# Reordering of work around the hand-over from the edge phase to the expert FFN: maximum and guard, row adds, feature copies and weight splits

A Trainium2 kernel in raw Bass, reviewed for correctness before it was run.

## The reference

~~~python
import numpy as np
import jax
import jax.numpy as jnp
def _softmax(x, axis=-1):
    return jax.nn.softmax(x, axis=axis)
def _gelu(x):
    return jax.nn.gelu(x, approximate=True)
def _silu(x):
    return jax.nn.silu(x)
def _sigmoid(x):
    return jax.nn.sigmoid(x)
def _layernorm(x, axis=-1, eps=1e-05):
    m = jnp.mean(x, axis=axis, keepdims=True)
    v = jnp.var(x, axis=axis, keepdims=True)
    return (x - m) / jnp.sqrt(v + eps)
def _scatter_add(tgt, idx, src, axis=0):
    return tgt.at[idx].add(src)
def _segment_sum(src, seg, n):
    return jax.ops.segment_sum(src, seg, n)
kernel_name = 'mk_gps_d1_gnn_r32_48c606'
def setup_inputs(seed: int=0):
    np.random.seed(seed)
    _w = jnp.asarray
    def _rec_inputs():
        import jax
        import jax.numpy as jnp
        _gk = jax.random.key(seed)
        x = -0.0003713 + 1 * jax.random.normal(jax.random.fold_in(_gk, 1), (3125, 256), jnp.float32)
        src = jax.random.randint(jax.random.fold_in(_gk, 2), (50000,), 0, 3125, jnp.int32)
        dst = jax.random.randint(jax.random.fold_in(_gk, 3), (50000,), 0, 3125, jnp.int32)
        _o = jnp.argsort(dst, stable=True)
        src = src[_o]
        dst = dst[_o]
        return (x, src, dst)
    x, src, dst = _rec_inputs()
    def _L0_gnn_setup():
        import jax, jax.numpy as jnp
        import numpy as np
        N = 50000
        E = 25000
        F_IN = 256
        K = 8
        F_OUT = 32
        NEG_SLOPE = 0.2
        key = jax.random.key(seed)
        k1, k2, k3, k4, k5, k6 = jax.random.split(key, 6)
        x = jax.random.normal(k1, (N, F_IN), dtype=jnp.float32)
        edge_index = jax.random.randint(k2, (2, E), 0, N, dtype=jnp.int64)
        W = jax.random.normal(k3, (F_IN, K * F_OUT), dtype=jnp.float32) * (2.0 / (F_IN + K * F_OUT)) ** 0.5
        b = jax.random.uniform(k4, (K * F_OUT,), dtype=jnp.float32)
        a_src = jax.random.normal(k5, (1, K, F_OUT), dtype=jnp.float32) * (2.0 / (K * F_OUT + 1)) ** 0.5
        a_trg = jax.random.normal(k6, (1, K, F_OUT), dtype=jnp.float32) * (2.0 / (K * F_OUT + 1)) ** 0.5
        return {'x': x, 'edge_index': edge_index, 'W': W, 'b': b, 'a_src': a_src, 'a_trg': a_trg}
    _L0_gnn_all = _L0_gnn_setup()
    _L0_gnn_in = {k: v for k, v in _L0_gnn_all.items() if k in ('W', 'b', 'a_src', 'a_trg')}
    del _L0_gnn_all
    def _L0_mix_setup():
        import jax, jax.numpy as jnp
        import numpy as np
        C_CURV = 1.0
        MIN_NORM = 1e-15
        BALL_EPS = 1e-05
        ATT_EPS = 1e-15
        DIM = 32
        def _norm(x):
            return jnp.clip(jnp.linalg.norm(x, axis=-1, keepdims=True), MIN_NORM)
        def proj(x, c):
            maxnorm = (1.0 - BALL_EPS) / jnp.sqrt(c)
            n = _norm(x)
            return jnp.where(n > maxnorm, x / n * maxnorm, x)
        def expmap0(u, c):
            sc = jnp.sqrt(c)
            n = _norm(u)
            return jnp.tanh(sc * n) * u / (sc * n)
        def logmap0(p, c):
            sc = jnp.sqrt(c)
            n = _norm(p)
            return jnp.arctanh(jnp.clip(sc * n, -1.0 + 1e-07, 1.0 - 1e-07)) * p / (sc * n)
        def mobius_add(x, y, c):
            x2 = jnp.sum(x * x, -1, keepdims=True)
            y2 = jnp.sum(y * y, -1, keepdims=True)
            xy = jnp.sum(x * y, -1, keepdims=True)
            num = (1 + 2 * c * xy + c * y2) * x + (1 - c * x2) * y
            den = 1 + 2 * c * xy + c * c * x2 * y2
            return num / jnp.clip(den, MIN_NORM)
        def conv1d(x, w, pad, groups=1):
            return jax.lax.conv_general_dilated(x, w, (1,), [(pad, pad)], dimension_numbers=('NCH', 'OIH', 'NCH'), feature_group_count=groups)
        def batchnorm(x, gamma, beta):
            mean = jnp.mean(x, axis=(0, 2), keepdims=True)
            var = jnp.var(x, axis=(0, 2), keepdims=True)
            xn = (x - mean) * jax.lax.rsqrt(var + 1e-05)
            return gamma[None, :, None] * xn + beta[None, :, None]
        def _reference_tuple_inner(x, w_qkv, bn_gamma, bn_beta, w_dw, w_pw, w_res, b_res):
            c = C_CURV
            h = logmap0(proj(x, c), c)
            h = jnp.transpose(h, (1, 2, 0))
            h = conv1d(h, w_qkv, pad=2)
            h = batchnorm(h, bn_gamma, bn_beta)
            h = jax.nn.relu(jnp.transpose(h, (2, 0, 1)))
            qkv = proj(expmap0(h, c), c)
            t = jnp.transpose(logmap0(proj(qkv, c), c), (1, 2, 0))
            s = conv1d(t, w_dw, pad=2, groups=t.shape[1])
            s = conv1d(s, w_pw, pad=0, groups=t.shape[1] // DIM)
            cat = jnp.concatenate([t, s], axis=1)
            ai = proj(expmap0(jnp.transpose(cat, (2, 0, 1)), c), c)
            t2 = logmap0(proj(ai, c), c)
            L, N, C2 = t2.shape
            g = C2 // (3 * DIM)
            qkv3 = jnp.transpose(t2, (1, 2, 0)).reshape(N, g, 3 * DIM, L)
            q, k, v = jnp.split(qkv3, 3, axis=2)
            q = jax.nn.relu(q)
            k = jax.nn.relu(k)
            vk = jnp.einsum('ngdl,ngel->ngde', v, k)
            out = jnp.einsum('ngde,ngdl->ngdl', vk, q)
            out = out / (jnp.sum(v, -1, keepdims=True) + ATT_EPS)
            out = jnp.transpose(out.reshape(N, g * DIM, L), (2, 0, 1))
            fx_h = proj(expmap0(out, c), c)
            ft = jnp.transpose(logmap0(proj(fx_h, c), c), (1, 2, 0))
            ft = conv1d(ft, w_res, pad=0) + b_res[None, :, None]
            fx = proj(expmap0(jnp.transpose(ft, (2, 0, 1)), c), c)
            residual = mobius_add(fx, x, c)
            return (fx, residual)
        key = jax.random.key(seed)
        ks = jax.random.split(key, 6)
        L, N, C, TD = (64, 16, 256, 256)
        x = jax.random.normal(ks[0], (L, N, C), jnp.float32) * 0.05
        w_qkv = jax.random.normal(ks[1], (3 * TD, C, 5), jnp.float32) / np.sqrt(C * 5)
        bn_gamma = jnp.ones((3 * TD,), jnp.float32)
        bn_beta = jnp.zeros((3 * TD,), jnp.float32)
        w_dw = jax.random.normal(ks[2], (3 * TD, 1, 5), jnp.float32) / np.sqrt(5.0)
        w_pw = jax.random.normal(ks[3], (3 * TD, DIM, 1), jnp.float32) / np.sqrt(DIM)
        w_res = jax.random.normal(ks[4], (C, 2 * TD, 1), jnp.float32) / np.sqrt(2 * TD)
        b_res = jnp.zeros((C,), jnp.float32)
        return {'x': x, 'w_qkv': w_qkv, 'bn_gamma': bn_gamma, 'bn_beta': bn_beta, 'w_dw': w_dw, 'w_pw': w_pw, 'w_res': w_res, 'b_res': b_res}
    _L0_mix_all = _L0_mix_setup()
    _L0_mix_in = {k: v for k, v in _L0_mix_all.items() if k in ('w_qkv', 'bn_gamma', 'bn_beta', 'w_dw', 'w_pw', 'w_res', 'b_res')}
    del _L0_mix_all
    def _L0_ffn_setup():
        import jax, jax.numpy as jnp
        import numpy as np
        BN_EPS = 0.001
        def _bn(h, g, b, m, v):
            return g * (h - m) * jax.lax.rsqrt(v + BN_EPS) + b
        key = jax.random.key(seed)
        ks = jax.random.split(key, 8)
        B, F, Df = (256, 64, 256)
        E, H, D = (8, 256, 256)
        s1 = 1.0 / np.sqrt(Df)
        s2 = 1.0 / np.sqrt(H)
        return {'x': jax.random.normal(ks[0], (B, F, Df), jnp.float32), 'Wr': jax.random.normal(ks[1], (Df, E), jnp.float32) * s1, 'br': jnp.zeros((E,), jnp.float32), 'W1': jax.random.normal(ks[2], (E, Df, H), jnp.float32) * s1, 'b1': jnp.zeros((E, H), jnp.float32), 'g1': jnp.ones((E, H), jnp.float32), 'be1': jnp.zeros((E, H), jnp.float32), 'm1': jnp.zeros((E, H), jnp.float32), 'v1': jnp.ones((E, H), jnp.float32), 'W2': jax.random.normal(ks[3], (E, H, H), jnp.float32) * s2, 'b2': jnp.zeros((E, H), jnp.float32), 'g2': jnp.ones((E, H), jnp.float32), 'be2': jnp.zeros((E, H), jnp.float32), 'm2': jnp.zeros((E, H), jnp.float32), 'v2': jnp.ones((E, H), jnp.float32), 'Wo': jax.random.normal(ks[4], (E, H, D), jnp.float32) * s2, 'bo': jnp.zeros((E, D), jnp.float32)}
    _L0_ffn_all = _L0_ffn_setup()
    _L0_ffn_in = {k: v for k, v in _L0_ffn_all.items() if k in ('Wr', 'br', 'W1', 'b1', 'g1', 'be1', 'm1', 'v1', 'W2', 'b2', 'g2', 'be2', 'm2', 'v2', 'Wo', 'bo')}
    del _L0_ffn_all
    return {'x': x, 'src': src, 'dst': dst, 'L0_gnn_W': _L0_gnn_in['W'], 'L0_gnn_b': _L0_gnn_in['b'], 'L0_gnn_a_src': _L0_gnn_in['a_src'], 'L0_gnn_a_trg': _L0_gnn_in['a_trg'], 'L0_mix_w_qkv': _L0_mix_in['w_qkv'], 'L0_mix_bn_gamma': _L0_mix_in['bn_gamma'], 'L0_mix_bn_beta': _L0_mix_in['bn_beta'], 'L0_mix_w_dw': _L0_mix_in['w_dw'], 'L0_mix_w_pw': _L0_mix_in['w_pw'], 'L0_mix_w_res': _L0_mix_in['w_res'], 'L0_mix_b_res': _L0_mix_in['b_res'], 'L0_ffn_Wr': _L0_ffn_in['Wr'], 'L0_ffn_br': _L0_ffn_in['br'], 'L0_ffn_W1': _L0_ffn_in['W1'], 'L0_ffn_b1': _L0_ffn_in['b1'], 'L0_ffn_g1': _L0_ffn_in['g1'], 'L0_ffn_be1': _L0_ffn_in['be1'], 'L0_ffn_m1': _L0_ffn_in['m1'], 'L0_ffn_v1': _L0_ffn_in['v1'], 'L0_ffn_W2': _L0_ffn_in['W2'], 'L0_ffn_b2': _L0_ffn_in['b2'], 'L0_ffn_g2': _L0_ffn_in['g2'], 'L0_ffn_be2': _L0_ffn_in['be2'], 'L0_ffn_m2': _L0_ffn_in['m2'], 'L0_ffn_v2': _L0_ffn_in['v2'], 'L0_ffn_Wo': _L0_ffn_in['Wo'], 'L0_ffn_bo': _L0_ffn_in['bo']}
def reference(x, src, dst, L0_gnn_W, L0_gnn_b, L0_gnn_a_src, L0_gnn_a_trg, L0_mix_w_qkv, L0_mix_bn_gamma, L0_mix_bn_beta, L0_mix_w_dw, L0_mix_w_pw, L0_mix_w_res, L0_mix_b_res, L0_ffn_Wr, L0_ffn_br, L0_ffn_W1, L0_ffn_b1, L0_ffn_g1, L0_ffn_be1, L0_ffn_m1, L0_ffn_v1, L0_ffn_W2, L0_ffn_b2, L0_ffn_g2, L0_ffn_be2, L0_ffn_m2, L0_ffn_v2, L0_ffn_Wo, L0_ffn_bo):
    import jax
    import jax.numpy as jnp
    def _L0_gnn_ref(x, edge_index, W, b, a_src, a_trg):
        import jax, jax.numpy as jnp
        import numpy as np
        N = 50000
        E = 25000
        F_IN = 256
        K = 8
        F_OUT = 32
        NEG_SLOPE = 0.2
        n = x.shape[0]
        loops = jnp.arange(n, dtype=edge_index.dtype)
        src = jnp.concatenate([edge_index[0], loops])
        trg = jnp.concatenate([edge_index[1], loops])
        h_prime = (x @ W + b).reshape(n, K, F_OUT)
        h_src = jnp.sum(h_prime * a_src, axis=2)
        h_trg = jnp.sum(h_prime * a_trg, axis=2)
        e = h_src[src] + h_trg[trg]
        e = jax.nn.leaky_relu(e, negative_slope=NEG_SLOPE)
        e = e - jnp.max(e)
        exp_e = jnp.exp(e)
        denom = jax.ops.segment_sum(exp_e, trg, num_segments=n)
        alpha = exp_e / (denom[trg] + 1e-10)
        msg = h_prime[src] * alpha[:, :, None]
        out = jax.ops.segment_sum(msg, trg, num_segments=n)
        return out.reshape(n, K * F_OUT)
    def _L0_mix_ref(x, w_qkv, bn_gamma, bn_beta, w_dw, w_pw, w_res, b_res):
        import jax, jax.numpy as jnp
        import numpy as np
        C_CURV = 1.0
        MIN_NORM = 1e-15
        BALL_EPS = 1e-05
        ATT_EPS = 1e-15
        DIM = 32
        def _norm(x):
            return jnp.clip(jnp.linalg.norm(x, axis=-1, keepdims=True), MIN_NORM)
        def proj(x, c):
            maxnorm = (1.0 - BALL_EPS) / jnp.sqrt(c)
            n = _norm(x)
            return jnp.where(n > maxnorm, x / n * maxnorm, x)
        def expmap0(u, c):
            sc = jnp.sqrt(c)
            n = _norm(u)
            return jnp.tanh(sc * n) * u / (sc * n)
        def logmap0(p, c):
            sc = jnp.sqrt(c)
            n = _norm(p)
            return jnp.arctanh(jnp.clip(sc * n, -1.0 + 1e-07, 1.0 - 1e-07)) * p / (sc * n)
        def mobius_add(x, y, c):
            x2 = jnp.sum(x * x, -1, keepdims=True)
            y2 = jnp.sum(y * y, -1, keepdims=True)
            xy = jnp.sum(x * y, -1, keepdims=True)
            num = (1 + 2 * c * xy + c * y2) * x + (1 - c * x2) * y
            den = 1 + 2 * c * xy + c * c * x2 * y2
            return num / jnp.clip(den, MIN_NORM)
        def conv1d(x, w, pad, groups=1):
            return jax.lax.conv_general_dilated(x, w, (1,), [(pad, pad)], dimension_numbers=('NCH', 'OIH', 'NCH'), feature_group_count=groups)
        def batchnorm(x, gamma, beta):
            mean = jnp.mean(x, axis=(0, 2), keepdims=True)
            var = jnp.var(x, axis=(0, 2), keepdims=True)
            xn = (x - mean) * jax.lax.rsqrt(var + 1e-05)
            return gamma[None, :, None] * xn + beta[None, :, None]
        def _reference_tuple_inner(x, w_qkv, bn_gamma, bn_beta, w_dw, w_pw, w_res, b_res):
            c = C_CURV
            h = logmap0(proj(x, c), c)
            h = jnp.transpose(h, (1, 2, 0))
            h = conv1d(h, w_qkv, pad=2)
            h = batchnorm(h, bn_gamma, bn_beta)
            h = jax.nn.relu(jnp.transpose(h, (2, 0, 1)))
            qkv = proj(expmap0(h, c), c)
            t = jnp.transpose(logmap0(proj(qkv, c), c), (1, 2, 0))
            s = conv1d(t, w_dw, pad=2, groups=t.shape[1])
            s = conv1d(s, w_pw, pad=0, groups=t.shape[1] // DIM)
            cat = jnp.concatenate([t, s], axis=1)
            ai = proj(expmap0(jnp.transpose(cat, (2, 0, 1)), c), c)
            t2 = logmap0(proj(ai, c), c)
            L, N, C2 = t2.shape
            g = C2 // (3 * DIM)
            qkv3 = jnp.transpose(t2, (1, 2, 0)).reshape(N, g, 3 * DIM, L)
            q, k, v = jnp.split(qkv3, 3, axis=2)
            q = jax.nn.relu(q)
            k = jax.nn.relu(k)
            vk = jnp.einsum('ngdl,ngel->ngde', v, k)
            out = jnp.einsum('ngde,ngdl->ngdl', vk, q)
            out = out / (jnp.sum(v, -1, keepdims=True) + ATT_EPS)
            out = jnp.transpose(out.reshape(N, g * DIM, L), (2, 0, 1))
            fx_h = proj(expmap0(out, c), c)
            ft = jnp.transpose(logmap0(proj(fx_h, c), c), (1, 2, 0))
            ft = conv1d(ft, w_res, pad=0) + b_res[None, :, None]
            fx = proj(expmap0(jnp.transpose(ft, (2, 0, 1)), c), c)
            residual = mobius_add(fx, x, c)
            return (fx, residual)
        return _reference_tuple_inner(x, w_qkv, bn_gamma, bn_beta, w_dw, w_pw, w_res, b_res)[0]
    def _L0_ffn_ref(x, Wr, br, W1, b1, g1, be1, m1, v1, W2, b2, g2, be2, m2, v2, Wo, bo):
        import jax, jax.numpy as jnp
        import numpy as np
        BN_EPS = 0.001
        def _bn(h, g, b, m, v):
            return g * (h - m) * jax.lax.rsqrt(v + BN_EPS) + b
        feat = jnp.mean(x, axis=0)
        w = jax.nn.softmax(feat @ Wr + br, axis=-1)
        h = jnp.einsum('bfd,edh->bfeh', x, W1) + b1
        h = jax.nn.relu(_bn(h, g1, be1, m1, v1))
        h = jnp.einsum('bfeh,ehk->bfek', h, W2) + b2
        h = jax.nn.relu(_bn(h, g2, be2, m2, v2))
        y = jnp.einsum('bfeh,ehd->bfed', h, Wo) + bo
        return jnp.einsum('bfed,fe->bfd', y, w)
    edge_index = jnp.stack([src, dst])
    xn = _layernorm(x, axis=-1)
    x = x + _L0_gnn_ref(xn, edge_index, L0_gnn_W, L0_gnn_b, L0_gnn_a_src, L0_gnn_a_trg) + _L0_mix_ref(xn[None], L0_mix_w_qkv, L0_mix_bn_gamma, L0_mix_bn_beta, L0_mix_w_dw, L0_mix_w_pw, L0_mix_w_res, L0_mix_b_res)[0]
    x = x + _L0_ffn_ref(_layernorm(x, axis=-1)[None], L0_ffn_Wr, L0_ffn_br, L0_ffn_W1, L0_ffn_b1, L0_ffn_g1, L0_ffn_be1, L0_ffn_m1, L0_ffn_v1, L0_ffn_W2, L0_ffn_b2, L0_ffn_g2, L0_ffn_be2, L0_ffn_m2, L0_ffn_v2, L0_ffn_Wo, L0_ffn_bo)[0]
    return x
_drawn_inputs = setup_inputs
def setup_inputs(seed=0):
    import zlib
    import numpy as np
    out = dict(_drawn_inputs(seed))
    spreads = {'L0_mix_bn_gamma': (1.0, 0.6),
     'L0_mix_bn_beta': (0.0, 0.562),
     'L0_mix_b_res': (0.0, 0.43),
     'L0_ffn_br': (0.0, 0.1),
     'L0_ffn_b1': (0.0, 0.381),
     'L0_ffn_g1': (1.0, 0.2),
     'L0_ffn_be1': (0.0, 0.376),
     'L0_ffn_m1': (0.0, 0.364),
     'L0_ffn_v1': (1.0, 0.6),
     'L0_ffn_b2': (0.0, 0.27),
     'L0_ffn_g2': (1.0, 0.2),
     'L0_ffn_be2': (0.0, 0.28),
     'L0_ffn_m2': (0.0, 0.28),
     'L0_ffn_v2': (1.0, 0.6),
     'L0_ffn_bo': (0.0, 0.1)}
    factors = {'L0_mix_w_dw': 8.0, 'L0_mix_w_pw': 8.0}
    for name, (base, spread) in spreads.items():
        noise = np.random.default_rng([zlib.crc32(name.encode()), seed]).standard_normal(out[name].shape)
        drawn = base * np.exp(spread * noise) if base else spread * noise
        out[name] = jnp.asarray(drawn.astype(out[name].dtype))
    for name, factor in factors.items():
        out[name] = (out[name] * factor).astype(out[name].dtype)
    return out
~~~

## The kernel before

This version passed the check below.

Parts that the change does not touch are left out, as marked.

~~~python
import itertools
import math
from contextlib import ExitStack
import numpy as np
import concourse.bass as bass
from concourse import mybir
F32 = mybir.dt.float32
F32R = mybir.dt.float32r
BF16 = mybir.dt.bfloat16
I32 = mybir.dt.int32
I16 = mybir.dt.int16
ALU = mybir.AluOpType
ACT = mybir.ActivationFunctionType
AX = mybir.AxisListType
P = 128
N = 3125
E = 50000
F = 256
KC = F // P
H = 8
DH = F // H
NT = -(-N // P)
LASTN = N - (NT - 1) * P
EVEN_ROWS = LASTN // 16 * 16
NPAD = NT * P
HW = F + 2 * H
ROW = F + H
XP = F + 2
C2 = 768
MC = C2 // P
OC = 512
NX = 8
LN_EPS, BN_EPS, FBN_EPS, ATT_EPS, GAT_EPS = 1e-5, 1e-5, 1e-3, 1e-15, 1e-10
MIN_NORM = 1e-15
MAXNORM = float(np.float32(1.0 - 1e-5))
ATANH_MAX = math.atanh(MAXNORM)
SLOPE = 0.2
EC = 12
EG = EC * P
NL = -(-E // EG)
LASTE = E - (NL - 1) * EG
REST, PART = divmod(LASTE, P)
LAST_CUT = 5
NG = NL + 1
CHUNKS = [EC] * (NL - 1) + [LAST_CUT, -(-LASTE // P) - LAST_CUT]
ROW_OF = list(range(NL)) + [NL - 1]
FROM = [0] * NL + [LAST_CUT]
TSHIFT = P.bit_length() - 1
PAD_DST = -1000000
SLOTS = 5
ROUNDS = 3 * -(-NT // 2)
EXPS = ROW
ROWC = 384
XT = 8
MIX0 = 2
CUT = 18
LEAD = 2
AHEAD = 8
ROW_PARTS = [(0, 8), (8, 16), (16, NT)]
TURNED = 8
WARM = 24
WARM_TOO = 10
LEADING = 2
STATS_AT = {3: 1, 10: 2}
ROOTS_AT = {5: 1, 12: 2}
TARGETS_IN = 20
PARTS = 3
XS = 4
FILL = [24, 28, 8, 54, 14]
BLOCKS = 7
BLOCK_TILES = [NT // BLOCKS + (i < NT % BLOCKS) for i in range(BLOCKS)]
FIRST_TILE = [sum(BLOCK_TILES[:b]) for b in range(BLOCKS)]
STEPS = [(e, i) for i in range(BLOCKS) for e in range(2)] + [(e, i) for e in range(2, NX) for i in range(BLOCKS)]
RAMP = 2 * BLOCKS
SHARE = RAMP + 1
FIRST_STEP = {e: STEPS.index((e, 0)) for e in range(NX)}
LAST_STEP = {e: STEPS.index((e, BLOCKS - 1)) for e in range(NX)}
SPLIT = {FIRST_STEP[e] - 2 + m: (e, m) for e in range(2, NX) for m in range(3)}
HALVES = [[(t, min(2, FIRST_TILE[b] + BLOCK_TILES[b] - t)) for t in range(FIRST_TILE[b], FIRST_TILE[b] + BLOCK_TILES[b], 2)]
          for b in range(BLOCKS)]
NA = 16
QUADS = [[[t for t in (start + q, start + 4 + q) if t < NT] for q in range(2)]
         for octet in range(0, NT, 8) for start in (octet, octet + 2) if start < NT]
QUADS = [[tiles for tiles in quad if tiles] for quad in QUADS]
SHARE_SUMS, SHARE_TILES = [0], [0]
# ... lines 86 to 88 left out
WIDE = SHARE + len(QUADS) + 1
PIECES = HALVES[0] + list(zip(FIRST_TILE[1:], BLOCK_TILES[1:]))
STRIP = 32
STRIPS = P // STRIP
TURNS = -(-NT // STRIPS)
MAXB = 512
# ... lines 95 to 97 left out
NARROW = len(STEPS) - 2
# ... lines 99 to 101 left out
PIECES_TO = [0]
# ... lines 103 to 116 left out
def program(nc, a, out):
    with ExitStack() as ctx:
        def sb(name, shape, dt=F32):
            return ctx.enter_context(nc.sbuf_tensor(name, shape, dt))
        def sem(name):
            return ctx.enter_context(nc.semaphore(name))
        table = nc.dram_tensor("projected_rows", [NPAD, ROW], F32, kind="Internal").ap()
        dst16 = nc.dram_tensor("targets16", [NL * EG], I16, kind="Internal").ap()
        bank = [ctx.enter_context(nc.psum_tensor(f"bank{i}", [P, 512], F32)) for i in range(8)]
        b_q, b_k, b_v, b_o, b_z, b_hte = bank[:6]
        b_seg = bank[6:8]
        with ExitStack() as late:
            def late_sb(name, columns_, dt=F32R):
                return late.enter_context(nc.sbuf_tensor(name, [P, columns_], dt))
# ... lines 131 to 145 left out
        FRH, FRL = (b[:, :].rearrange("p (k n) -> p k n", k=KC) for b in (frh_all, frl_all))
# ... lines 147 to 153 left out
        with ExitStack() as early_stack:
            def early_sb(name, columns_, dt=F32):
                return early_stack.enter_context(nc.sbuf_tensor(name, [P, columns_], dt))
# ... lines 157 to 161 left out
        FM = sb("feat_rows", [P, KC, NPAD])
        mixed = FM[:, :, :].rearrange("p c (t n) -> p t c n", n=P)
        ACC = sb("sums", [P, NT + 1, ROW])
        G = [sb(f"G{i}", [P, EC, ROW]) for i in range(SLOTS)]
# ... lines 166 to 169 left out
        U = sb("U", [P, 2, 3, OC])
# ... lines 171 to 174 left out
        TT = [b[:, 0:2 * MC * P].rearrange("p (c n) -> p c n", c=MC) for b in (tt_all, tt_odd)]
# ... lines 176 to 256 left out
        S = ohf[1][:, 0:2 * XP].rearrange("p (k n) -> p k n", k=KC)
# ... lines 258 to 319 left out
        def _(sp):
# ... lines 321 to 366 left out
            def rows_back(b):
# ... lines 368 to 371 left out
                if whole_ < BLOCK_TILES[b]:
                    sp.dma_start(xst[b % 2][0:LASTN, whole_, :], a["x"][(NT - 1) * P:N, :]).then_inc(x_back[b % 2], 16)
            for g in range(2, NG):
                if g == NT + MIX0 + 4:
                    sp.wait_ge(s["o_tr"], NT)
# ... lines 377 to 410 left out
        def _(pool):
# ... lines 412 to 427 left out
            def gather(grp):
# ... lines 429 to 434 left out
                for c in range(CHUNKS[grp]):
                    if settled and c == 5:
                        need(pool, s["hte_ready"], grp - LEAD + 2)
                    if settled and c == 9 and t < NT:
                        pool.wait_ge(s["u_mm"], 3 * t + 3)
                    g.indirect_dma_start(
# ... lines 441 to 446 left out
            pool.wait_ge(s["tout"], 16 * NT)
            for grp in range(NG):
                gather(grp)
            pool.wait_ge(s["r_mm"], NT)
            g.memset(bo_raw, 0.0).then_inc(s["bo_clear"], 1)
        @block.scalar
        def _(act):
            A = nc.scalar
# ... lines 455 to 552 left out
            def scaled(t):
                A.activation(mixed[:, t], mixed[:, t], ACT.Identity, scale=nd["ff"][:, t:t + 1]).then_inc(s["scaled"], 1)
            def split_weights(e, m):
                act.wait_ge(w_raw[e % 2], 48 * (e // 2 + 1))
                if e < 2:
                    act.wait_ge(s["g_free"], NG - 3)
                else:
                    done = LAST_STEP[e - 2] + 1
# ... lines 561 to 571 left out
            act.wait_ge(s["baff_ready"], 1)
            for g in range(NG):
                t = g - MIX0
                if 0 <= t - 1 < NT:
                    out_features(t - 1)
                if 0 <= t < NT:
                    squares(t)
                if 1 <= g < NG - 1:
                    exponentials(g + 1)
                if 0 <= t < NT:
# ... lines 582 to 615 left out
                if g == NT + MIX0 + 3:
                    for tt in range(FIRST_TILE[2], NT):
                        scaled(tt)
                if g == NG - 2:
                    for e in range(2):
                        for m in range(3):
                            split_weights(e, m)
            def rstd(i):
                first_, n = PIECES[i]
                act.wait_ge(s["rstd_in"], i + 1)
                cols = slice(first_, first_ + n)
                chain.link(A.activation(nd["t2"][:, cols], nd["t1"][:, cols], ACT.Ln))
                A.activation(nd["rstd"][:, cols], nd["t2"][:, cols], ACT.Exp, scale=-0.5).then_inc(s["rstd_out"], 1)
            def norm2(i):
                first_, n = PIECES[i]
                act.wait_ge(s["xs2_in"], i + 1)
                for t in range(first_, first_ + n):
                    A.activation(ACC[:, t, 0:F].rearrange("p (c n) -> p c n", c=KC), mixed[:, t], ACT.Identity,
                                 bias=nd["nb"][:, t:t + 1], scale=nd["rstd"][:, t:t + 1]).then_inc(s["xs2_ready"], 1)
            def features2(t, n, half):
                act.wait_ge(s["tr2_done"], t + n)
                A.copy(FRH[:, :, t * P:(t + n) * P].rearrange("p k (t n) -> p k t n", n=P),
                       bank[6 + half][:, 0:n * F].rearrange("p (t k n) -> p k t n", k=KC, n=P)).then_inc(s["frh_ready"], n)
            def scores_copied(b):
                act.wait_ge(s["lgt_mm"], b + 1)
                need(act, s["lg_mm"], b)
                A.copy(lgt[:, 0:BLOCK_TILES[b] * P], bank[6][0:2 * NX, 0:BLOCK_TILES[b] * P]).then_inc(s["lgt_in"], 1)
            def softmax(b):
                act.wait_ge(s["sm_in"], b + 1)
                tiles = slice(FIRST_TILE[b], FIRST_TILE[b] + BLOCK_TILES[b])
                A.activation(gate[:, tiles, :], gate[:, tiles, :], ACT.Exp).then_inc(s["sm_out"], 1)
            def hidden(n, layer):
                (e, b), par = STEPS[n], n % 2
                cols = columns(b)
                mm, done, hi, lo = (s[f"h{layer + 1}_{x}"] for x in ("mm", "r", "hi", "lo"))
                for m in range(KC):
                    act.wait_ge(mm, n * KC + m + 1)
                    if m == 0:
                        need(act, lo, n)
                    j = e * KC + m
                    A.activation(hid[layer][:, m, 0:cols], bank[2 * layer + m][:, 0:cols], ACT.Relu, bias=faff[:, 2 * layer + 1, j:j + 1],
                                 scale=faff[:, 2 * layer, j:j + 1]).then_inc(done, 1)
                if layer == 0:
                    if n == 1 or n % 2 and 4 < n < RAMP - 1:
                        features_of((n + 1) // 2)
                    need(act, s["h2_mm"], (n - 1) * KC)
                else:
                    need(act, s["y_mm"], PIECES_TO[max(n - 1, 0)])
                act.wait_ge(done, n * KC + KC)
                A.copy(hidh[layer][par][:, :, 0:cols], hid[layer][:, :, 0:cols]).then_inc(hi, 1)
            def features_of(b):
                for half, (t, n) in enumerate(HALVES[b]):
                    features2(t, n, half)
            rstd(0)
            norm2(0)
            rstd(1)
            features2(*HALVES[0][0], 0)
            norm2(1)
            features2(*HALVES[0][1], 1)
            hidden(0, 0)
            scores_copied(0)
            rstd(2)
            norm2(2)
            total = NX * BLOCKS
            for n in range(total):
                b, odd = divmod(n, 2)
                if not odd and 0 < b < BLOCKS - 1:
                    rstd(b + 2)
                    norm2(b + 2)
                if n == 2:
                    features_of(2)
                if n + 1 < total:
                    hidden(n + 1, 0)
                if odd and b + 1 < BLOCKS:
                    scores_copied(b + 1)
                if n in SPLIT:
                    split_weights(*SPLIT[n])
                if n == 0:
                    softmax(0)
                hidden(n, 1)
                if odd and b + 1 < BLOCKS:
                    softmax(b + 1)
                if n == SHARE - 2:
                    act.wait_ge(s["gates"], BLOCKS)
                    A.copy(g3[:, :, 0:NX].bitcast(F32R), gate[:, :, :])
                    A.copy(g3[:, :, 2 * NX:3 * NX].bitcast(F32R), gate[:, :, :])
                    act.wait_ge(s["bo_in"], 16 * 3 * STRIPS)
                    A.copy(bo_hi.bitcast(F32R), bo_raw).then_inc(s["g3_hi"], 1)
                if n == SHARE:
                    act.wait_ge(s["gt_tr"], 1)
                    A.copy(gT3[:, 0:4 * P], bank[6][:, 0:4 * P])
                    A.copy(gT3[:, 4 * P:6 * P], bank[7][:, 0:2 * P])
                    A.copy(gT3[0:STRIP, 6 * P:7 * P], bank[7][0:STRIP, 2 * P:3 * P]).then_inc(s["gt_ready"], 1)
            act.wait_ge(s["y_tile"], 2)
            store(act, NT - 2, 0, P, "out_act")
            act.wait_ge(s["y_tile"], 3)
            store(act, NT - 1, EVEN_ROWS, LASTN, "out_act")
        @block.tensor
        def _(pe):
            T = nc.tensor
            def keep_busy(count):
                for _ in range(count):
                    T.transpose(bank[7][:, 0:P], ident[:, :], ident[:, :])
# ... lines 719 to 807 left out
            def sums_of(g):
# ... lines 809 to 811 left out
                return ins
            def largest_turned():
                pe.wait_ge(s["mx_tr"], 1)
                T.transpose(b_hte[0:1, 0:P], mx2[:, 0:1], ident[:, :]).then_inc(s["mx_mm"], 1)
# ... lines 816 to 864 left out
                pe.wait_ge(s["o_ready"], t + 1)
                need(pe, s["mixed_ready"], t)
                for c in range(4):
                    ins = T.transpose(b_o[:, c * P:(c + 1) * P], qbuf[t % 2][:, c * P:(c + 1) * P], ident[:, :])
                ins.then_inc(s["o_tr"], 1)
            def mixed_out(t):
                pe.wait_ge(s["oT_ready"], t + 1)
                for c in range(4):
                    half, src = divmod(c, 2)
                    ins = T.matmul(b_o[:, 0:F], oT[:, c * P:(c + 1) * P], wres[:, 2 * src + half, :], start=(c == 0), stop=(c == 3))
                ins.then_inc(s["r_mm"], 1)
            for t in range(TURNED, NT):
                turn(t)
                covariance(range(t - TURNED, t - TURNED + 1))
            covariance(range(NT - TURNED, CUT))
            targets(0)
            more_targets(0)
            covariance(range(CUT, NT)).then_inc(s["cov_mm"], 1)
            spread()
            targets(1)
            more_targets(1)
            pe.wait_ge(s["fs_ready"], NT)
            sums(0)
            variances()
            for g in range(1, NG):
                t = g - MIX0
                if g == NG - 2:
                    fill(FILL[0])
                if g + 1 < NG:
                    targets(g + 1)
                if 0 <= t - 1 < NT:
                    out_features(t - 1)
                if 0 <= t < NT:
                    u_rows(t)
                early_rounds, late_rounds = rounds_of(t) if -1 <= t < NT else ((), ())
                for r in early_rounds:
                    channels(r)
                if g >= NG - 2:
                    fill(FILL[g - NG + 3])
                sums(g)
                if g == NG - 1:
                    largest_turned()
                    guard_spread()
                more_sums(g - 1)
                if g + 1 < NG:
                    more_targets(g + 1)
                if 0 <= t - 1 < NT:
                    mixed_out(t - 1)
                for r in late_rounds:
                    channels(r)
            more_sums(NG - 1)
            fill(FILL[3])
            def turn2(t, n, half, b):
                need(pe, s["frl_ready"], FIRST_TILE[b])
                need(pe, s["lgt_in"], b)
                if half == 1:
                    need(pe, s["sm_in"], b)
                if t == HALVES[0][1][0]:
                    fill(FILL[4])
                for j in range(n):
                    pe.wait_ge(s["xs2_ready"], t + j + 1)
                    for c in range(KC):
                        ins = T.transpose(bank[6 + half][:, j * F + c * P:j * F + (c + 1) * P], ACC[:, t + j, c * P:(c + 1) * P], ident[:, :])
                ins.then_inc(s["tr2_done"], n)
            def scores(b):
                pe.wait_ge(s["frl_ready"], FIRST_TILE[b] + BLOCK_TILES[b])
                if b == 0:
                    pe.wait_ge(s["wr_lo"], 1)
                rows = slice(FIRST_TILE[b] * P, (FIRST_TILE[b] + BLOCK_TILES[b]) * P)
                o = bank[6][0:2 * NX, 0:BLOCK_TILES[b] * P]
                for k in range(KC):
                    T.matmul(o, wr2[:, k, :], FRH[:, k, rows], start=(k == 0), stop=False)
                for k in range(KC):
                    ins = T.matmul(o[0:NX, :], wrh[:, k, :], FRL[:, k, rows], start=False, stop=(k == KC - 1))
                ins.then_inc(s["lgt_mm"], 1)
            def scores_turned(b):
                pe.wait_ge(s["lgt_in"], b + 1)
                for j in range(BLOCK_TILES[b]):
                    ins = T.transpose(bank[7][:, j * 2 * NX:(j + 1) * 2 * NX], lgt[:, j * P:(j + 1) * P], ident[0:2 * NX, 0:2 * NX])
                ins.then_inc(s["lg_mm"], 1)
            def split_product(out_, lh, ll, rh, rl, k):
# ... lines 946 to 970 left out
            def second(n):
# ... lines 972 to 978 left out
                for m in range(KC):
                    if n == 0 and m == KC - 1:
                        turns_of(1)
                    w = slice(m * P, (m + 1) * P)
# ... lines 983 to 986 left out
            def third(n):
# ... lines 988 to 994 left out
                for i, tiles in enumerate(pieces(n)):
                    if 0 < n < len(STEPS) - 1:
                        pe.wait_ge(s["y_add"], PIECES_TO[n - 1] + min(i + 1, len(pieces(n - 1))))
                    for j in tiles:
                        nodes_, y = output_of(n, i, j)
                        if n < WIDE or n >= NARROW:
                            for k in range(KC):
                                ins = split_product(y, hidh[1][par][:, k, nodes_], hidl[1][par][:, k, nodes_],
# ... lines 1003 to 1038 left out
            for n in range(total):
                b, odd = divmod(n, 2)
                if n + 1 < total:
                    first(n + 1)
                if odd and b + 1 < BLOCKS:
                    scores(b + 1)
                if n == 0:
                    scores_turned(0)
                second(n)
                if odd and b + 1 < BLOCKS:
                    scores_turned(b + 1)
                if not odd and 0 < b < BLOCKS - 1:
                    turns_of(b + 1)
                if n >= 1:
# ... lines 1053 to 1059 left out
        def _(dve):
            V = nc.vector
# ... lines 1062 to 1240 left out
            def scores(g):
# ... lines 1242 to 1249 left out
                with dve.If(more > 0):
                    V.memset(dcur[:, 0:1], 0.0)
                    with dve.Fori(1, more + 1) as w:
                        done = dve.snap(turns_a)
                        tile = nc.s_assert_within(dve.snap(tile_of[g] + w), 0, NT - 1,
                                                  skip_runtime_bounds_check_because="a group's last window starts at or before its last target")
                        lower, upper = halves(tile)
                        dve.drain()
# ... lines 1258 to 1281 left out
            def largest_weights(g):
                par = g % 2
                weights_ = exps(par) if g < NG - 1 else G[g % SLOTS][:, :, F:ROW]
                parts = [(P, slice(0, CHUNKS[g]))] if g < NG - 1 else [(P, slice(0, REST - LAST_CUT)), (PART, slice(REST - LAST_CUT, REST - LAST_CUT + 1))]
                for rows, cs in parts:
                    ins = V.tensor_tensor(mxe[0:rows, cs, :], mxe[0:rows, cs, :], weights_[0:rows, cs, :], ALU.max)
                return ins
            def messages(g):
                ch, par = CHUNKS[g], g % 2
                if g < NG - 1:
                    largest_weights(g)
                m3 = G[g % SLOTS][:, 0:ch, 0:F].rearrange("p c (h d) -> p c h d", h=H)
# ... lines 1294 to 1299 left out
            def window_key(out_, offset, column_, order):
                order(V.scalar_tensor_tensor(out=out_, in0=offset, scalar=0.0, in1=column_, op0=ALU.is_ge, op1=ALU.mult))
                order(V.scalar_tensor_tensor(out=out_, in0=offset, scalar=float(P), in1=out_, op0=ALU.is_lt, op1=ALU.mult))
                order(V.tensor_scalar(out_, out_, -1.0, None, ALU.add))
            def collect(g):
                ch, par = CHUNKS[g], g % 2
                tile, more = tile_of.pop(g), more_of.pop(g)
# ... lines 1307 to 1309 left out
                with dve.If(more > 0):
                    V.memset(dcur[:, 0:1], 0.0)
                    with dve.Fori(1, more + 1) as w:
                        done = dve.snap(turns_b)
                        later = nc.s_assert_within(dve.snap(tile + w), 0, NT - 1,
                                                   skip_runtime_bounds_check_because="a group's last window starts at or before its last target")
                        dve.drain()
                        V.tensor_scalar(dcur[:, 0:1], dcur[:, 0:1], float(P), None, ALU.add)
# ... lines 1318 to 1396 left out
            def with_bias(t):
                V.scalar_tensor_tensor(out=mixed[:, t], in0=mixed[:, t], scalar=nd["rs"][:, t:t + 1], in1=bres[:, :].rearrange("p (c n) -> p c n", c=KC),
                                       op0=ALU.mult, op1=ALU.add).then_inc(s["ft_ready"], 1)
            def add_rows(b):
                n = BLOCK_TILES[b]
                partial = FIRST_TILE[b] + n == NT
# ... lines 1403 to 1408 left out
                V.tensor_scalar(nd["t0"][:, tiles], nd["no2"][:, tiles], MIN_NORM ** 2, None, ALU.max).then_inc(s["rsq_in"], 1)
            def scale_out(tiles):
                rs, fsq = nd["rs"][:, tiles], nd["fsq"][:, tiles]
                newton(rs, nd["t0"][:, tiles], nd["t1"][:, tiles])
                link(V.reciprocal(fsq, fsq))
                link(V.tensor_scalar(fsq, fsq, A2, None, ALU.mult))
                link(V.tensor_scalar(rs, rs, ATANH_MAX, None, ALU.mult))
                link(V.tensor_tensor(rs, rs, fsq, ALU.min))
                dve.wait_ge(s["mixed_ready"], tiles.stop)
            for g in range(1, NG):
                t = g - MIX0
                if g == NT + MIX0 + 1:
                    scale_in(slice(NA, NT))
                if g == NT + MIX0 + 2:
                    dve.wait_ge(s["nf2_ready"], NT)
                    V.tensor_scalar(nd["t0"], nd["nf2"], MIN_NORM ** 2, None, ALU.max).then_inc(s["th_in"], 1)
                if t > NT:
                    dve.wait_ge(s["exp_done"], g + 1)
                messages(g)
                if g == NG - 1:
                    link(largest_weights(g))
                    link(V.tensor_reduce(tiny[:, 0:1], mxe[:, :, :], AX.XY, ALU.max))
                    V.tensor_reduce(mx2[:, 0:1], tiny[:, 0:3], AX.X, ALU.max).then_inc(s["mx_tr"], 1)
                collect(g - 1)
                if g == NG - 1:
                    dve.wait_ge(s["mx_mm"], 1)
                    V.tensor_reduce(mxr[0:1, :], b_hte[0:1, 0:P], AX.X, ALU.max).then_inc(s["mx_red"], 1)
                if t < NT:
                    scores(g + 1)
                if g + 2 < NG:
                    window(g + 2)
                if 0 <= t < NT:
                    mix(t)
                if g + 1 < NG:
                    targets_of(g + 1)
                if 0 <= t < NT:
                    ratio(t)
                if g == NT + MIX0 + 3:
                    add_rows(0)
                if t >= NT and g + 1 < NG:
                    scores(g + 1)
                if g == NA + MIX0 + 1:
                    scale_in(slice(0, NA))
                if g == NA + MIX0 + 2:
                    dve.wait_ge(s["rsq_out"], 7)
                    scale_out(slice(0, NA))
                if NA + MIX0 + 2 <= g < NA + MIX0 + 2 + NA // 2:
                    for i in range(2):
                        with_bias(2 * (g - NA - MIX0 - 2) + i)
                if g == NT + MIX0 + 1:
                    dve.wait_ge(s["w_ffn"], 48)
                    v_ = fvec[:, 4:10:5, :]
                    link(V.tensor_scalar(v_, v_, FBN_EPS, None, ALU.add))
                    V.sem_inc(s["faff_in"], 1)
                    dve.wait_ge(s["rsq_out"], 8)
                    scale_out(slice(NA, NT))
                    for tt in range(NA, NT):
                        with_bias(tt)
                    dve.wait_ge(s["faff_out"], 1)
                    scale_, bias_ = faff[:, 0:4:2, :], faff[:, 1:4:2, :]
                    newton(scale_, v_, ftmp[:, :, :])
                    link(V.tensor_tensor(scale_, scale_, fvec[:, 1:10:5, :], ALU.mult))
                    link(V.tensor_tensor(bias_, fvec[:, 0:10:5, :], fvec[:, 3:10:5, :], ALU.subtract))
                    link(V.tensor_tensor(bias_, bias_, scale_, ALU.mult))
                    V.tensor_tensor(bias_, bias_, fvec[:, 2:10:5, :], ALU.add).then_inc(s["faff_out"], 1)
                    dve.wait_ge(s["wr_hi"], 1)
                    V.tensor_tensor(wrl[:, :, :], wr[:, :, :], wrh[:, :, :].bitcast(F32), ALU.subtract).then_inc(s["wr_lo"], 1)
                if g == NT + MIX0 + 2:
                    dve.wait_ge(s["rsq_out"], 9)
                    newton(nd["ff"], nd["t0"], nd["t1"])
                    V.tensor_tensor(nd["n"], nd["t0"], nd["ff"], ALU.mult).then_inc(s["th_in"], 1)
                    dve.wait_ge(s["th_out"], 1)
                    link(V.tensor_scalar(nd["t1"], nd["t1"], MAXNORM, None, ALU.min))
                    V.tensor_tensor(nd["ff"], nd["ff"], nd["t1"], ALU.mult).then_inc(s["ff_ready"], 1)
            def split_weights(e, m):
                dve.wait_ge(s["w_hi"], 3 * e + m + 1)
                V.tensor_tensor(ew[:, e % 2, 1, m], raw[e % 2][:, m], ew[:, e % 2, 0, m].bitcast(F32), ALU.subtract).then_inc(s["w_lo"], 1)
            split_weights(0, 0)
            split_weights(0, 1)
            add_rows(1)
            dve.wait_ge(s["mx_mm"], 2)
            link(V.tensor_scalar(guard[:, :], b_hte[:, 256:257], GAT_EPS, 1e-37, ALU.mult, ALU.max))
            collect(NG - 1)
            dve.wait_ge(s["acc_done"], NG)
            dve.drain()
            def weights_of(tiles):
                link(V.tensor_scalar(winv[:, tiles, :], ACC[:, tiles, F:ROW], guard[:, 0:1], None, ALU.add))
                V.reciprocal(winv[:, tiles, :], winv[:, tiles, :]).then_inc(s["winv_ready"], 1)
            weights_of(slice(0, BLOCK_TILES[0]))
            def node_rows(i):
                weigh_rows(i)
                residual(i)
            def weigh_rows(i):
                first_, n = PIECES[i]
                ts = slice(first_, first_ + n)
                b = max(i - 1, 0)
                dve.wait_ge(s["winv_ready"], min(b, 1) + 1)
                y = ACC[:, ts, 0:F].rearrange("p t (h d) -> p t h d", h=H)
                link(V.tensor_tensor(y, y, winv[:, ts, :][:, :, :, None].broadcast_to([P, n, H, DH]), ALU.mult))
            def residual(i):
                first_, n = PIECES[i]
                ts = slice(first_, first_ + n)
                m = mixed[:, ts]
                dve.wait_ge(s["rows_added"], max(i - 1, 0) + 1)
                link(V.tensor_tensor(m, m, ACC[:, ts, 0:F].rearrange("p t (c n) -> p t c n", c=KC), ALU.add))
            def statistics(i):
                first_, n = PIECES[i]
                cols = slice(first_, first_ + n)
                for t in range(first_, first_ + n):
                    ins = V.bn_stats(stats[:, t, :], mixed[:, t])
                link(ins)
                for t in range(first_, first_ + n):
                    ins = V.bn_aggr(mv[:, t, :], stats[:, t, :])
                link(ins)
                V.tensor_scalar(nd["t1"][:, cols], mv[:, cols, 1], LN_EPS, None, ALU.add).then_inc(s["rstd_in"], 1)
            def rstd(i):
                first_, n = PIECES[i]
                cols = slice(first_, first_ + n)
                dve.wait_ge(s["rstd_out"], i + 1)
                newton(nd["rstd"][:, cols], nd["t1"][:, cols], nd["t2"][:, cols])
                V.scalar_tensor_tensor(out=nd["nb"][:, cols], in0=mv[:, cols, 0], scalar=-1.0, in1=nd["rstd"][:, cols],
                                       op0=ALU.mult, op1=ALU.mult).then_inc(s["xs2_in"], 1)
# ... lines 1531 to 1556 left out
            def add_outputs(n):
                e, b = STEPS[n]
                need(dve, s["y_add"], PIECES_TO[n])
                for i, tiles in enumerate(pieces(n)):
                    dve.wait_ge(s["y_mm"], PIECES_TO[n] + i + 1)
                    for j in tiles:
                        nodes_, y = output_of(n, i, j)
                        t = FIRST_TILE[b] + j
                        rows = nodes_.stop - nodes_.start
                        m = mixed[0:rows, t]
                        if n < WIDE or n >= NARROW:
                            ins = V.scalar_tensor_tensor(out=m, in0=y.rearrange("p (c n) -> p c n", c=KC), scalar=gate[0:rows, t, e:e + 1],
                                                         in1=m, op0=ALU.mult, op1=ALU.add)
                            continue
                        high, low_ = (y[:, q * F:(q + 1) * F].rearrange("p (c n) -> p c n", c=KC) for q in range(2))
                        link(V.scalar_tensor_tensor(out=m, in0=high, scalar=gate[0:rows, t, e:e + 1], in1=m, op0=ALU.mult, op1=ALU.add))
                        ins = V.scalar_tensor_tensor(out=m, in0=low_, scalar=gate[0:rows, t, e:e + 1], in1=m, op0=ALU.mult, op1=ALU.add)
                    ins.then_inc(s["y_tile"] if n == len(STEPS) - 1 else s["y_add"], 1)
            def split_gates():
                dve.wait_ge(s["g3_hi"], 1)
                V.memset(g3[:, :, 3 * NX:STRIP], 0.0)
                V.tensor_tensor(g3[:, :, NX:2 * NX], gate[:, :, :], g3[:, :, 0:NX], ALU.subtract)
                link(V.tensor_scalar(bo_hi, bo_hi, keep[:, 0:1], None, ALU.mult))
                V.scalar_tensor_tensor(out=bo_split, in0=bo_raw, scalar=low[:, 0:1], in1=bo_hi, op0=ALU.mult, op1=ALU.add).then_inc(s["g3_in"], 1)
            def add_shares(i):
                quad = QUADS[i - 1]
                dve.wait_ge(s["y_add"], PIECES_TO[SHARE + i])
                dve.wait_ge(s["bo_mm"], SHARE_TILES[i])
                for q, tiles in enumerate(quad):
                    m = mixed[:, tiles[0]:tiles[-1] + 1:STRIPS]
                    V.tensor_tensor(m, m, bank[6 + q][:, 0:len(tiles) * F].rearrange("p (t c n) -> p t c n", c=KC, n=P), ALU.add).then_inc(s["x2b"], 1)
                dve.wait_ge(s["x2b"], SHARE_SUMS[i])
            def rest_rows_of(b):
                for half, (t, n) in enumerate(HALVES[b]):
                    rest_rows(t, n, half)
            node_rows(0)
            statistics(0)
            weigh_rows(1)
            rstd(0)
            residual(1)
            statistics(1)
            split_weights(0, 2)
            rstd(1)
            rest_rows(*HALVES[0][0], 0)
            weights_of(slice(BLOCK_TILES[0], NT))
            rest_rows(*HALVES[0][1], 1)
            split_weights(1, 0)
            node_rows(2)
            statistics(2)
            rest_of(0, 0)
            rstd(2)
            softmax_in(0)
            rest_rows_of(1)
            total = NX * BLOCKS
            for n in range(total):
                b, odd = divmod(n, 2)
                if not odd and 0 < b < BLOCKS - 1:
                    rest_rows_of(b + 1)
                if n + 1 < total:
                    rest_of(n + 1, 0)
                if n == 0:
                    softmax_out(0)
                if odd and b + 2 < BLOCKS:
                    statistics(b + 3)
                if n < 2:
                    split_weights(1, n + 1)
                if n in SPLIT:
                    split_weights(*SPLIT[n])
                if odd and b + 1 < BLOCKS:
                    softmax_in(b + 1)
                if odd and b + 2 < BLOCKS:
                    rstd(b + 3)
                rest_of(n, 1)
                if odd and b + 1 < BLOCKS:
                    softmax_out(b + 1)
                if n >= 1:
                    add_outputs(n - 1)
                if not odd and b + 2 < BLOCKS:
                    add_rows(b + 2)
                    node_rows(b + 3)
                if n == SHARE - 1:
                    split_gates()
                if SHARE < n <= SHARE + len(QUADS):
                    add_shares(n - SHARE)
            add_outputs(total - 1)
def _layout(i):
    def g(name):
        return np.asarray(i[name])
    def cols(v):
        return v.reshape(NX, KC, P).transpose(2, 0, 1).reshape(P, NX * KC)
    def chunked(v):
        return v.reshape((2, 4, 3, 32) + v.shape[1:]).swapaxes(1, 2).swapaxes(0, 1)
    def per_partition(v):
        return chunked(v).reshape(MC, P).T
    whole = (NL - 1) * EG
    tail = {k + "_t": g(k)[whole:whole + LASTE // P * P].reshape(LASTE // P, P).T for k in ("src", "dst")}
    arrays = {
        **tail,
        "x": g("x"), "src": g("src"), "dst": g("dst"),
        "src_l": g("src")[:whole].reshape(NL - 1, EC, P).transpose(2, 0, 1),
        "dst_l": g("dst")[:whole].reshape(NL - 1, EC, P).transpose(2, 0, 1),
        "xT": g("x").T, "WT": g("L0_gnn_W").T, "b": g("L0_gnn_b"), "bcol": g("L0_gnn_b").reshape(KC, P).T,
        "acol": np.concatenate([g("L0_gnn_a_src").reshape(KC, P).T, g("L0_gnn_a_trg").reshape(KC, P).T], axis=1),
        "wqkv": chunked(g("L0_mix_w_qkv")[:, :, 2]).reshape(C2, F).T,
# ... lines 1661 to 1669 left out
def kernel(**inputs):
# ... lines 1671 to 1674 left out
    args = {k: nc.dram_tensor(f"in_{k}", v.shape, mybir.dt.from_np(v.dtype), kind="ExternalInput").ap() for k, v in arrays.items()}
    out = nc.dram_tensor("out", (N, F), F32, kind="ExternalOutput").ap()
# ... lines 1677 to 1680 left out
~~~

## The change

The change shortens the critical path between the end of the graph-attention sums and the first expert steps. The largest weight is turned before the last group's sums, the last `collect` comes ahead of the guard, and the second block's row add moves into the edge loop. Block 1's features are copied ahead of the step loop. The low halves of expert 0's weights are computed later on the Vector engine, closer to the steps that use them.

~~~diff
--- before.py
+++ after.py
@@ -655,9 +655,9 @@
                     j = e * KC + m
                     A.activation(hid[layer][:, m, 0:cols], bank[2 * layer + m][:, 0:cols], ACT.Relu, bias=faff[:, 2 * layer + 1, j:j + 1],
                                  scale=faff[:, 2 * layer, j:j + 1]).then_inc(done, 1)
                 if layer == 0:
-                    if n == 1 or n % 2 and 4 < n < RAMP - 1:
+                    if n % 2 and 4 < n < RAMP - 1:
                         features_of((n + 1) // 2)
                     need(act, s["h2_mm"], (n - 1) * KC)
                 else:
                     need(act, s["y_mm"], PIECES_TO[max(n - 1, 0)])
@@ -675,8 +675,9 @@
             hidden(0, 0)
             scores_copied(0)
             rstd(2)
             norm2(2)
+            features_of(1)
             total = NX * BLOCKS
             for n in range(total):
                 b, odd = divmod(n, 2)
                 if not odd and 0 < b < BLOCKS - 1:
@@ -900,11 +901,12 @@
                 for r in early_rounds:
                     channels(r)
                 if g >= NG - 2:
                     fill(FILL[g - NG + 3])
+                if g == NG - 1:
+                    largest_turned()
                 sums(g)
                 if g == NG - 1:
-                    largest_turned()
                     guard_spread()
                 more_sums(g - 1)
                 if g + 1 < NG:
                     more_targets(g + 1)
@@ -1444,8 +1446,9 @@
                 if 0 <= t < NT:
                     ratio(t)
                 if g == NT + MIX0 + 3:
                     add_rows(0)
+                    add_rows(1)
                 if t >= NT and g + 1 < NG:
                     scores(g + 1)
                 if g == NA + MIX0 + 1:
                     scale_in(slice(0, NA))
@@ -1482,14 +1485,11 @@
                     V.tensor_tensor(nd["ff"], nd["ff"], nd["t1"], ALU.mult).then_inc(s["ff_ready"], 1)
             def split_weights(e, m):
                 dve.wait_ge(s["w_hi"], 3 * e + m + 1)
                 V.tensor_tensor(ew[:, e % 2, 1, m], raw[e % 2][:, m], ew[:, e % 2, 0, m].bitcast(F32), ALU.subtract).then_inc(s["w_lo"], 1)
-            split_weights(0, 0)
-            split_weights(0, 1)
-            add_rows(1)
+            collect(NG - 1)
             dve.wait_ge(s["mx_mm"], 2)
             link(V.tensor_scalar(guard[:, :], b_hte[:, 256:257], GAT_EPS, 1e-37, ALU.mult, ALU.max))
-            collect(NG - 1)
             dve.wait_ge(s["acc_done"], NG)
             dve.drain()
             def weights_of(tiles):
                 link(V.tensor_scalar(winv[:, tiles, :], ACC[:, tiles, F:ROW], guard[:, 0:1], None, ALU.add))
@@ -1594,13 +1594,14 @@
             weigh_rows(1)
             rstd(0)
             residual(1)
             statistics(1)
-            split_weights(0, 2)
+            split_weights(0, 0)
             rstd(1)
             rest_rows(*HALVES[0][0], 0)
             weights_of(slice(BLOCK_TILES[0], NT))
             rest_rows(*HALVES[0][1], 1)
+            split_weights(0, 1)
             split_weights(1, 0)
             node_rows(2)
             statistics(2)
             rest_of(0, 0)
@@ -1617,8 +1618,10 @@
                 if n == 0:
                     softmax_out(0)
                 if odd and b + 2 < BLOCKS:
                     statistics(b + 3)
+                if n == 0:
+                    split_weights(0, 2)
                 if n < 2:
                     split_weights(1, n + 1)
                 if n in SPLIT:
                     split_weights(*SPLIT[n])
~~~

## The check

The check is the build for the chip, then a run in the instruction-level simulator with its race detector on. The run must end, and the outputs must be finite and agree with the reference within bounds. The ways it can end:

A. it passes
B. a data race: two accesses to the same memory (SBUF, PSUM or DRAM) that nothing orders, a PSUM bank conflict among them
C. a semaphore race: a wait that different increments can meet, or an increment or clear that is not ordered with a wait and can change what the wait sees
D. deadlock or hang: instructions wait on each other for ever, whether the build finds the cycle, the simulator stops, or the run times out
E. NaN or inf turns up in an output or on the way
F. wrong values: finite, but they differ from the reference by more than the check allows
G. a read of memory that was never written or still holds another tile's data, or an access out of bounds
H. the build refuses the kernel: no space, an operand or instruction that the hardware rules do not allow, or a check of the builder such as low-precision accumulation
I. the chip stops the program with an error

## The review, before the run

Sizes: NT=25, NG=34, KC=2, BLOCKS=7, BLOCK_TILES=[4,4,4,4,3,3,3]. STEPS starts (0,0),(1,0),(0,1), so step 1 already belongs to expert 1.

**Weight splits: least trusted.** Every `split_weights` on DVE increments the one counter `s["w_lo"]`, so a PE wait on it names a position in the order of splits.
- Old order: (0,0),(0,1),(0,2),(1,0), then (1,1) at n=0 and (1,2) at n=1. That is count 3e+m+1, the same numbering as `dve.wait_ge(s["w_hi"], 3 * e + m + 1)`.
- New order: (0,0),(0,1),(1,0), then (0,2),(1,1) at n=0 and (1,2) at n=1.

PE's `first(1)` multiplies by expert 1's first matrix, low half included. Its wait is in lines left out, but the old kernel fixes it. To cover (1,0) in the old order the wait needs at least 4. It cannot be 5, because (1,1) came after `rest_of(1, 0)`, which itself needs `first(1)`. No other DVE signal after the old (1,0) reaches PE before `first(1)`. The change does not touch the PE waits, so the value is still 4.

In the new order only three increments happen before the loop. The fourth is `split_weights(0, 2)`, inside DVE's n=0 trip and after `rest_of(n + 1, 0)`. Engine by engine:
- PE: in its n=0 trip `first(1)` comes before `scores_turned(0)` and `second(0)`. It waits for `w_lo` >= 4 and the value is 3.
- DVE: `softmax_in(0)`, ahead of its loop, needs the turned scores (`lg_mm`) from PE's `scores_turned(0)`, which stands behind `first(1)`. Even past that, `rest_of(1, 0)` needs `h1_hi` from `hidden(1, 0)`, which waits for `h1_mm` from `first(1)`.
- ACT: the moved `features_of(1)` waits for `tr2_done` >= 6. Only the turns of block 0 (4) are done; the next are in `second(0)`, also behind `first(1)`.

All three engines stop, and nothing else increments `w_lo`. The cycle does not depend on data or timing.

The other counts would hold. `first(0)` needs 1 and `second(0)` needs 2; both splits precede `rest_of(0, 0)`. `third(0)` at 3 would be met by the wrong split, but it follows `second(1)`, whose 5 covers (0,2).

**`features_of(1)` moved.** Taken alone it closes. `turn2` for block 1 needs `frl_ready` 4, `lgt_in` 1, `sm_in` 1 and `xs2_ready` up to 8. ACT's `scores_copied(0)` and `norm2(2)` come first, and DVE's `softmax_in(0)` does not wait for it. The copy still reads banks 6 and 7 behind `tr2_done`.

**`largest_turned()` before `sums(NG-1)`.** It waits for `mx_tr`, which DVE sends after `messages(33)` and before `collect(32)`. Neither needs `sums(33)`. `b_hte` was last read by `scores(33)` one trip earlier. `mx_mm` still counts 1 then 2. Safe.

**`collect(NG-1)` before the guard.** It needs the last sums and `more_sums`. PE's `guard_spread` reads the maximum DVE announced as `mx_red` inside the g loop, so no new cycle arises. `guard` is first used in `weights_of`. Safe.

**`add_rows(1)` at g=30.** It uses `xst[1]`, a different buffer from block 0's. ACT's loop at g=30 scales only from `FIRST_TILE[2]`, so tiles 0 to 7 appear to be scaled earlier. The SP position of `rows_back(1)` is not shown. If it sat behind DVE's later groups this would be another hang; with two free buffers it is probably issued beside block 0's.

**Shapes, dtypes, numerics, space.** No operand, tile or arithmetic changes; only order does. No new uninitialised read or PSUM overlap was found.

Chances: A 5%, B 2%, C 2%, D 87%, E 0.5%, F 1.5%, G 1%, H 0.5%, I 0.5%.

Forecast: D

## The result

The version deadlocked.

~~~text
DeadlockException: Deadlock detected!
simulate(): machine quiescent with 9 timeline(s) still parked — deadlock:
  core 0 I-17532: parked on SemWait { wait: SyncWait { sync_type: semaphore, id: 204, ant_name: Some("lg_mm"), wait_mode: sem_ge_imm, wait_value: Some(1), wait_reg: None }, receive_overhead_ns: 7 }
  core 0 I-17534: parked on DeviceAcquire { device: Engine { engine: DVE, component: WAIT_STAGE }, role: OTHER, parts: DeviceParts { mask: 65535, mode: 0 } }
  core 0 I-17536: parked on DeviceAcquire { device: Engine { engine: DVE, component: WAIT_STAGE }, role: OTHER, parts: DeviceParts { mask: 65535, mode: 0 } }
  core 0 I-17538: parked on DeviceAcquire { device: Engine { engine: DVE, component: WAIT_STAGE }, role: OTHER, parts: DeviceParts { mask: 65535, mode: 0 } }
  core 0 I-17539: parked on DeviceAcquire { device: Engine { engine: DVE, component: WAIT_STAGE }, role: OTHER, parts: DeviceParts { mask: 65535, mode: 0 } }
  core 0 I-18769: parked on SemWait { wait: SyncWait { sync_type: semaphore, id: 96, ant_name: Some("barrier_Pool_Activation_PE_DVE_SP_gather"), wait_mode: sem_ge_imm, wait_value: Some(4), wait_reg: None }, receive_overhead_ns: 8 }
  core 0 I-228: parked on SemWait { wait: SyncWait { sync_type: semaphore, id: 218, ant_name: Some("rows_added"), wait_mode: sem_ge_imm, wait_value: Some(3), wait_reg: None }, receive_overhead_ns: 0 }
  core 0 I-2948: parked on SemWait { wait: SyncWait { sync_type: semaphore, id: 199, ant_name: Some("tr2_done"), wait_mode: sem_ge_imm, wait_value: Some(6), wait_reg: None }, receive_overhead_ns: 4 }
  core 0 I-8384: parked on SemWait { wait: SyncWait { sync_type: semaphore, id: 220, ant_name: Some("w_lo"), wait_mode: sem_ge_imm, wait_value: Some(4), wait_reg: None }, receive_overhead_ns: 12 }
  Core 0: PE waits for DVE, DVE waits for PE.
  The program has branches, so an instruction said to be still to come may never run.
  Core 0: PE is stuck at I-8384 (EventSemaphore, just before kernel.py:948): w_lo (Sem220) is 3 and must be >= 4. DVE I-17554 (TensorTensor, kernel.py:1488) would add 1, but comes 13 instructions after I-17532, where DVE is stuck; 20 more instructions would add to it.
  Core 0: DVE is stuck at I-17532 (TensorReduce, kernel.py:1540): lg_mm (Sem204) is 0 and must be >= 1. PE I-8401 (Matmult, kernel.py:945) would add 1, but comes 16 instructions after I-8384, where PE is stuck; 6 more instructions would add to it.
[cut]
~~~

## The repair

A later version passed the same check. Against the failing version:

~~~diff
--- before.py
+++ after.py
@@ -1595,38 +1595,37 @@
             rstd(0)
             residual(1)
             statistics(1)
             split_weights(0, 0)
             rstd(1)
             rest_rows(*HALVES[0][0], 0)
             weights_of(slice(BLOCK_TILES[0], NT))
             rest_rows(*HALVES[0][1], 1)
             split_weights(0, 1)
+            split_weights(0, 2)
             split_weights(1, 0)
             node_rows(2)
             statistics(2)
             rest_of(0, 0)
             rstd(2)
             softmax_in(0)
             rest_rows_of(1)
             total = NX * BLOCKS
             for n in range(total):
                 b, odd = divmod(n, 2)
                 if not odd and 0 < b < BLOCKS - 1:
                     rest_rows_of(b + 1)
                 if n + 1 < total:
                     rest_of(n + 1, 0)
                 if n == 0:
                     softmax_out(0)
                 if odd and b + 2 < BLOCKS:
                     statistics(b + 3)
-                if n == 0:
-                    split_weights(0, 2)
                 if n < 2:
                     split_weights(1, n + 1)
                 if n in SPLIT:
                     split_weights(*SPLIT[n])
                 if odd and b + 1 < BLOCKS:
                     softmax_in(b + 1)
                 if odd and b + 2 < BLOCKS:
                     rstd(b + 3)
                 rest_of(n, 1)
~~~

## Which parts matter

Each of these was run through the same check:

- only the part of the repair at lines 1604 to 1604 (from `split_weights(1, 0)`) of the failing version: failed with a data race ("RaceCondition: Single-core race (core 0) / READ(ew) without proper synchronization with prior op WRITE(ew) which is DVE instruction #883, but this READ is only synchronized with DVE instructions through #882. / Prior Instruction I-17558 : DVE TensorTensor wait:S[w_hi]>=5 out=[dt.float32r@ew_set+5120:[[6144, 128], [1, 512]]] in=[dt.float32@wqkv_set+512:[[1536, 128], [1, 512]], dt.float32@ew_set+3584:[[6144, 128], [1, 512]]] op=AluOpType.subtract  update:S[w_lo]++1")
- only the part of the repair at lines 1622 to 1623 (from `if n == 0:`) of the failing version: deadlocked, as before

## Why

**The fault.** DVE's `split_weights` adds one to a single counter, `.then_inc(s["w_lo"], 1)`, so a wait on `w_lo` names a position in the order of the splits, not a matrix. In the passing version DVE ran (0,0), (0,1), (0,2), (1,0) before its step loop, then (1,1) and (1,2). Position was 3e+m+1, and (1,0) was the fourth.

The change moved `split_weights(0, 2)` into the loop under `if n == 0:` and left `split_weights(1, 0)` before it. Only three splits now precede the loop, and (1,0) is the third. No PE wait on `w_lo` was changed.

**PE in code order.** In the trip n=0, `first(n + 1)`, that is `first(1)`, stands before `scores_turned(0)`. `STEPS[1]` is (1,0), expert 1's first step. PE stops at I-8384: "w_lo (Sem220) is 3 and must be >= 4". The instruction that would raise `lg_mm`, I-8401 at kernel.py:945, comes 16 instructions later.

**DVE in code order.** `softmax_in(0)` stands before the loop, and the fourth split stands inside it. DVE stops at I-17532, kernel.py:1540, with `lg_mm` at 0 and needing 1. Its next `w_lo` increment, I-17554 at kernel.py:1488, comes 13 instructions later.

So PE waits for an increment behind DVE's wait, and DVE waits for an increment behind PE's wait. By DVE's order the low half that `first(1)` needs, (1,0), had already been issued. Only the count was one short.

The totals agree. Experts 0 to 7 give 24 splits; 3 are done, so 21 remain, which is the tool's one plus "20 more". `lg_mm` has 7 increments, the tool's one plus 6.

The other waits are consequences. `tr2_done` >= 6 is the first half of `features_of(1)`, whose turns are issued in `second(0)`, after `first(1)`. `rows_added` >= 3 needs `add_rows(2)`, which is in DVE's loop.

**The repair.** It restores the order (0,0), (0,1), (0,2), (1,0), (1,1), (1,2). Both parts are needed.
- Line 1604 alone adds `split_weights(0, 2)` before `split_weights(1, 0)`. The deadlock goes, since (1,0) is fourth again. The copy under `if n == 0:` still runs, so (0,2) is counted twice and becomes fifth as well, and (1,1) becomes sixth. That run raced on `ew`. The prior write carries `wait:S[w_hi]>=5`, which is 3e+m+1 for (1,1), and the read was ordered only through the DVE instruction before it. This fits a PE wait at position five that was met by the duplicate; the message does not name the reader.
- Removing lines 1622 to 1623 alone still leaves three splits before the loop, and it deadlocked as before.

Together the two parts are a cure: each position again stands for the matrix that the unchanged waits mean.

**Not involved.** The moved `features_of(1)`, `largest_turned()`, `collect(NG - 1)` and `add_rows(1)`, and the later places of (0,0) and (0,1), all stay in the version that passed.

**Not settled.** The body of `first` and its waits are left out, so placing I-8384 in `first(1)` rests on the value 4, on `STEPS` and on I-8401 coming later. Lowering PE's wait instead was not run. Any wait for (0,2), also out of sight, would have to be checked against its new position.

## On a chip

Yes, the kernel would hang: PE and DVE each wait on a semaphore whose increment stands behind the other's wait, whatever the data or the timing. This rests on the code order and on the Trainium skill, "Debugging Trainium Hangs", which lists an unsatisfiable set of semaphore waits among the causes of kernel hangs; no run on a chip is shown.

## The review in hindsight

The review was right in letter, semaphore and place. The step that decided it was to treat `w_lo` as a position and write out the order of splits before and after: "In the new order only three increments happen before the loop. The fourth is `split_weights(0, 2)`, inside DVE's n=0 trip".

The PE wait value was out of sight, so the review bounded it from the old kernel, which had passed. At least 4 was needed to cover (1,0), and 5 was impossible because (1,1) came after `rest_of(1, 0)`. The tool printed "must be >= 4".

It then walked each engine to its stop. It named PE at `first(1)`, DVE at `softmax_in(0)` on `lg_mm`, and ACT on `tr2_done` >= 6, and all three waits appear in the message. It also went through the other moved pieces one by one, leaving open only where `rows_back(1)` stands on SP for `add_rows(1)`, and the repaired version keeps every one of them.

Its remark that `third(0)` "would be met by the wrong split" is neither confirmed nor refuted by a run. It is in the same family as the race that the half repair produced. No real flaw shows.

## What to carry to other kernels

When one semaphore counts a series of unlike pieces of work, its waits name positions, so moving, adding or dropping one producer can change what unchanged waits mean. Write the order of increments before and after, and compare each position with the waits that did not change. A position that comes too late can deadlock, and a duplicate that fills a position early can let a reader through before its data, as the run with only line 1604 showed. For a late position, check whether its increment stands behind a wait that the waiting engine must itself satisfy.
